# A change to a kernel

A Trainium2 kernel in raw Bass. Each change is traced through the code before it is run; then its result is given, and at the end why.

## The inputs

From the reference program:

~~~python
kernel_name = 'mk_prb_d1_jaxref_r4_5be171'
~~~

The reference program's inputs, by name, type and shape:

~~~text
L0_attn_x: float32 [8, 512, 256]
L0_attn_WQ: float32 [256, 256]
L0_attn_WK: float32 [256, 256]
L0_attn_WV: float32 [256, 256]
L0_attn_WO: float32 [256, 256]
L0_ffn_Wq: float32 [16, 256, 64]
L0_ffn_Wk: float32 [16, 256, 64]
L0_ffn_Wv: float32 [16, 8, 256, 64]
L0_ffn_Wo: float32 [16, 8, 64, 256]
L0_ffn_Wsel_v: float32 [16, 8, 256]
L0_ffn_Wsel_o: float32 [16, 8, 256]
L0_ffn_ln1_g: float32 [256]
L0_ffn_ln1_b: float32 [256]
L0_ffn_ln2_g: float32 [256]
L0_ffn_ln2_b: float32 [256]
L0_ffn_W1: float32 [256, 1024]
L0_ffn_b1: float32 [1024]
L0_ffn_W2: float32 [1024, 256]
L0_ffn_b2: float32 [256]
~~~

## The kernel

This version passes the check below. Parts that the changes do not touch are left out, as marked.

~~~python
from contextlib import ExitStack
import concourse.bass as bass
from concourse import mybir
B, S, D = 8, 512, 256
H = 16
CA = D // H
P, E = 64, 8
F = 1024
NROT = 32
HALF = NROT // 2
EPS = 1e-5
NP = 128
TT = S // NP
KC = D // NP
FC = F // NP
HP = H // 2
# ... lines 17 to 19 left out
STK = 6 * CA
STRIP = 2 * CA
BIG = 1e30
SIG_ONE = 17.4
PAIRS = B * HP
SLOTS = 8
UNITS = 2 * SLOTS
PRO, FIRST, INNER, LAST, TAIL = range(5)
BEHIND = ("R", "AT", "AC", "ON", "U", "UH", "UL", "J", "YA")
AHEAD = ("P", "V", "QK", "ST", "QH", "QL", "SO", "RP", "RS", "PA", "PB", "VN", "SQ", "SK")
PE_FILL = [[("R", 0), ("AT", 0), ("AC", 0)],
# ... lines 31 to 33 left out
           [("J", 3), ("V", 4), ("J", 4)],
           [("V", 5), ("J", 5), ("QK", 0), ("QK", 1)],
           [("J", 6), ("V", 6)],
           [("ST", 0), ("ST", 1), ("V", 7), ("J", 7)]]
# ... lines 38 to 45 left out
DVE_FILL = [[("ON", 0), ("U", 0), ("U", 1)],
            [("U", 2)],
            [("V", 0), ("U", 3), ("V", 1)],
            [("V", 2), ("U", 4), ("V", 3)],
            [("U", 5), ("V", 4), ("U", 6)],
            [("V", 5), ("U", 7), ("QL", 0), ("QL", 1)],
            [("V", 6), ("RECIP", 0)],
            [("V", 7), ("YA", 0)]]
# ... lines 54 to 62 left out
def present(kind, job):
    if job[0] in BEHIND:
        return kind in (INNER, LAST, TAIL)
    if job[0] in AHEAD:
        return kind in (PRO, FIRST, INNER)
    return kind in (FIRST, INNER, LAST)
def fill(kind, table, s):
    return [j for j in table[s] if present(kind, j)]
def fills(kind, table):
    return [j for s in range(SLOTS) for j in fill(kind, table, s)]
W_JOBS = {k: [j for j in fills(k, PE_FILL) if j[0] in ("AT", "AC", "P", "V", "QK")] for k in range(5)}
NW = len(W_JOBS[INNER])
W_BASE = {PRO: 0, FIRST: len(W_JOBS[PRO]), INNER: len(W_JOBS[PRO]) + len(W_JOBS[FIRST]) - NW}
W_BASE[LAST] = W_BASE[INNER]
W_BASE[TAIL] = W_BASE[LAST] + len(W_JOBS[LAST])
def w_at(kind, it, job):
    i = W_BASE[kind] + W_JOBS[kind].index(job)
    return i % 2, it * (NW // 2) + i // 2, it * NW + i
def t_jobs(kind, bank):
    out = []
    for s in range(SLOTS):
        for j in fill(kind, PE_FILL, s):
            if (j[0] == "R" and bank == 0) or j == ("ST", bank):
                out.append(j)
        if kind in (FIRST, INNER, LAST):
# ... lines 88 to 92 left out
for i in range(2):
    T_BASE[PRO, i] = 0
    T_BASE[FIRST, i] = len(T_JOBS[PRO, i])
    T_BASE[INNER, i] = T_BASE[LAST, i] = T_BASE[FIRST, i] + len(T_JOBS[FIRST, i]) - NT[i]
    T_BASE[TAIL, i] = T_BASE[LAST, i] + len(T_JOBS[LAST, i])
def t_at(kind, it, bank, job):
    return it * NT[bank] + T_BASE[kind, bank] + T_JOBS[kind, bank].index(job)
def build(nc, x, wqk, wv, wo, wsel, w_out, w1, w2, b1, rows, ident, ident_h, mask, rope, rank, out):
    f32, bf16, f32r = mybir.dt.float32, mybir.dt.bfloat16, mybir.dt.float32r
    ALU, ACT, AX = mybir.AluOpType, mybir.ActivationFunctionType, mybir.AxisListType
# ... lines 103 to 105 left out
    gv_d = nc.dram_tensor("gv_d", (HP, B, NP, TT * 2 * E), f32).ap()
    go_d = nc.dram_tensor("go_d", (B, HP, 2, E, S), f32).ap()
    a_d = nc.dram_tensor("a_d", (B, HP, 2, CA, S), f32).ap()
    den_d = nc.dram_tensor("den_d", (B, HP, 2, S), f32).ap()
    rden_d = nc.dram_tensor("rden_d", (B, H, S), f32).ap()
    with ExitStack() as ctx:
        def sb(name, shape, dt=f32):
            return ctx.enter_context(nc.sbuf_tensor(name, shape, dt))
        def sem(name):
            return ctx.enter_context(nc.semaphore(name))
        ident_sb = sb("ident_sb", [NP, NP])
# ... lines 117 to 134 left out
        go = sb("go", [NP, E, S])
# ... lines 136 to 166 left out
        best = sb("best", [NP, TT, 2 * H])
        rest = rot[:, 0].rearrange("q t g c -> q g t c")
        pe8 = pt_e[:].rearrange("q j t s -> q (j t) s")
        pc8 = pt_c[:].rearrange("q j t s -> q (j t) s")
        def rows_view(ap):
            return ap.rearrange("q a (c n) -> q (a c) n", n=D)
# ... lines 173 to 179 stand in the diff
        goT_out = pe8[:, 6]
        wsel_sb = vm[:, 0].rearrange("q (k n) -> q k n", k=KC)
        w1_sb = go[:, 0:4].rearrange("q (k a) s -> q k (a s)", k=KC)
        w2_sb = go[:, 4:8].rearrange("q a (c n) -> q (a c) n", n=D)
        hT = pe8
        x_c = x_sb
        s1 = [rows_view(probs[:, 0]), rows_view(pc8[:, 4:6])]
        s1T = probs[:, 1]
        acc = rows_view(pc8[:, 6:8])
# ... lines 189 to 194 left out
        bank = [ctx.enter_context(nc.psum_tensor(f"bank{i}", [NP, S], f32)) for i in range(8)]
        ybank = bank[0:2]
        sbank = bank[2:4]
        tbank = bank[4:6]
        wbank = bank[6:8]
# ... lines 200 to 205 left out
        wq_split = sem("wq_split")
        wv_split = [sem("wv_split0"), sem("wv_split1")]
        wo_split = [sem("wo_split0"), sem("wo_split1")]
        norm_step = sem("norm_step")
# ... lines 210 to 217 stand in the diff
        gates_ready = sem("gates_ready")
        xs_out = sem("xs_out")
        gv_stored = sem("gv_stored")
        go_stored = sem("go_stored")
# ... lines 222 to 256 left out
        resid_ready = sem("resid_ready")
        fin_step = sem("fin_step")
        fin_ready = sem("fin_ready")
# ... lines 260 to 265 stand in the diff
            return 2 * b + 2 if b < B - 1 else 2 * b + 1
        block = ctx.enter_context(nc.Block())
        @block.sync
        def _(sp):
            for dst, src in ((ident_sb[:], ident), (ident_hb[:], ident_h), (mask_sb[:], mask), (rope_sb[:], rope),
                             (rank_sb[:], rank), (b1_sb[:], b1), (wsel_sb, wsel)):
                sp.dma_start(dst, src).then_inc(consts_in, 16)
# ... lines 273 to 282 left out
            load_wq(0)
            for j in range(2):
                load_wv(0, j)
# ... lines 286 to 297 stand in the diff
                if b > 0:
                    store_gates(b - 1)
                if b == 1:
# ... lines 301 to 310 stand in the diff
                sp.dma_start(gv[:].rearrange("q t j e -> q (t j e)"), gv_d[bass.ds(p, 1), bass.ds(b, 1)].rearrange("o r q c -> (o r q) c")).then_inc(gv_in, 16)
            def load_go(p, b, half):
                es = slice(half * E // 2, (half + 1) * E // 2)
                for j in range(2):
                    sp.dma_start(go[j * P:(j + 1) * P, es, :], go_d[bass.ds(b, 1), bass.ds(p, 1), j, es, :].rearrange("o r e s -> (o r) e s").to_broadcast([P, E // 2, S])).then_inc(go_in[half], 16)
# ... lines 316 to 321 left out
            def v_full(kind, it, i):
                sp.wait_ge(w_full, w_at(kind, it, ("V", i))[2] + 1)
            def v_gated(kind, it):
                at, prior, _ = w_at(kind, it, ("V", 7))
                sp.wait_ge(w_free[at], prior + 1)
            def body(p, b, kind, before=None, after=None, weights=False, more=False):
# ... lines 328 to 334 left out
                if before is not None:
                    store_a(*before, kind, it)
                    sp.wait_ge(u_ready, it * E - E // 2)
# ... lines 338 to 342 left out
                if after is not None:
                    v_full(kind, it, 3)
                    load_x(after[1], 0)
                if before is not None:
                    sp.wait_ge(u_ready, it * E)
                load_go(p, b, 1)
                if after is not None:
                    v_full(kind, it, 7)
                    load_x(after[1], 1)
                    v_gated(kind, it)
# ... lines 353 to 359 stand in the diff
            v_gated(PRO, 0)
            load_gv(0, 1)
            def middle(p):
# ... lines 363 to 370 left out
            with sp.Fori(1, HP - 1) as p:
# ... lines 372 to 374 left out
            body(HP - 1, 0, INNER, before=(HP - 2, B - 1), after=(HP - 1, 2))
            middle(HP - 1)
            body(HP - 1, B - 2, INNER, before=(HP - 1, B - 3))
            body(HP - 1, B - 1, LAST, before=(HP - 1, B - 2))
# ... lines 379 to 383 left out
            store_a(HP - 1, B - 1, TAIL, PAIRS - 1)
# ... lines 385 to 387 left out
            sp.wait_ge(wo_split[1], HP)
            sp.dma_start(den_all, den_d.rearrange("b p j s -> (b p j) s")).then_inc(den_in, 16)
            sp.wait_ge(u_ready, E * PAIRS)
            sp.dma_start(w1_sb, w1).then_inc(c_in, 16)
            sp.dma_start(w2_sb, w2).then_inc(c_in, 16)
            def load_aT(b):
                for k in range(KC):
                    sp.dma_start(aT[:, k], a_d[b, k * HP // 2:(k + 1) * HP // 2].rearrange("p j c s -> (p j c) s")).then_inc(aT_in, 16)
                    sp.dma_start(rden_b[:, k], rden_d[b, k * HP:(k + 1) * HP].unsqueeze(1).to_broadcast([HP, CA, S])).then_inc(aT_in, 16)
# ... lines 397 to 399 left out
            sp.wait_ge(o_done, E * PAIRS)
# ... lines 401 to 412 left out
        def _(pool):
# ... lines 414 to 418 left out
            def halves(high, low, src, zeros, step, done):
                nc.gpsimd.tensor_tensor(high, src, zeros, ALU.add).then_inc(wsplit_step, 1)
# ... lines 421 to 430 left out
            def split_wo(p, j):
                pool.wait_ge(st_in[j], 32 * p + 32)
                es = slice(j * E // 2, (j + 1) * E // 2)
                halves(wo_h[:, es].rearrange("q (a e) d -> q a (e d)", a=2), wo_l[:, es].rearrange("q (a e) d -> q a (e d)", a=2),
                       st[:, j].rearrange("q (a n) -> q a n", a=2),
                       zero_hb[:, None, :].to_broadcast([NP, 2, S]), 5 * p + 4 + j, wo_split[j])
            def split_x(b):
# ... lines 438 to 447 stand in the diff
                n = it + 1 if kind != PRO else 0
                def step(k):
                    pool.wait_ge(pool_step, n * 5 + k)
# ... lines 451 to 462 left out
                def do(job):
                    name, e = job
                    if name == "VC":
# ... lines 466 to 468 left out
                        nc.gpsimd.tensor_tensor(v_sb[:].rearrange("q t j c -> q (t j c)"), v_next[:].rearrange("q t j c -> q (t j c)"), zero_hb[:], ALU.add).then_inc(vc_ready, 1)
                    elif name == "VA":
# ... lines 471 to 473 left out
                        nc.gpsimd.tensor_tensor(va[:, :, :, 0:CA], va_next[:], zero_hb[:, 0:TT * 2 * CA].rearrange("q (t j c) -> q t j c", t=TT, j=2), ALU.add).then_inc(vc_ready, 1)
                    elif name == "UL":
                        of = it - 1 if kind != TAIL else it
                        pool.wait_ge(uh_done, of * E + e + 1)
                        nc.gpsimd.tensor_tensor(u_l[:, e % 2], uf[:, e % 2], u_h.bitcast(f32)[:, e % 2], ALU.subtract).then_inc(ul_done, 1)
                    elif name == "RD":
# ... lines 480 to 482 left out
                        nc.gpsimd.tensor_tensor(rden_w[:].rearrange("q t j c -> q (t j) c"), rden[:].rearrange("q t j -> q (t j)").unsqueeze(2).to_broadcast([NP, TT * 2, P]),
                                                zero_hb[:].rearrange("q (t c) -> q t c", c=P), ALU.add).then_inc(rden_wide, 1)
                    elif name == "RP":
# ... lines 486 to 491 left out
                        nc.gpsimd.tensor_tensor(rot[:, 3], c, cos, ALU.mult).then_inc(pool_step, 1)
                    elif name == "RS":
                        step(1)
                        nc.gpsimd.tensor_tensor(a, rot[:, 0], rot[:, 1], ALU.subtract)
                        nc.gpsimd.tensor_tensor(c, rot[:, 2], rot[:, 3], ALU.add).then_inc(rope_ready, 1)
                    elif name == "PA":
                        nc.gpsimd.tensor_tensor(part[:, :, :, 0, :], src, zeros, ALU.add).then_inc(pool_step, 1)
                        step(2)
                        nc.gpsimd.tensor_tensor(rest, src, part[:, :, :, 0, :], ALU.subtract).then_inc(pool_step, 1)
                    elif name == "PB":
                        step(3)
                        nc.gpsimd.tensor_tensor(part[:, :, :, 1, :], rest, zeros, ALU.add).then_inc(pool_step, 1)
# ... lines 504 to 507 left out
                    elif name == "SQ":
                        step(5)
                        nc.gpsimd.tensor_tensor(sq[:, :, 0:3, :], pq[:, :, 0:1, :].to_broadcast([NP, 2 * TT, 3, CA]),
                                                zero_hb[:, 0:6 * TT * CA].rearrange("q (g s c) -> q g s c", s=3, c=CA), ALU.add)
# ... lines 512 to 517 left out
                for s in range(SLOTS):
                    for job in fill(kind, POOL_FILL, s):
                        do(job)
                    if wv_next and s == SLOTS - 2:
                        split_wq(p + 1)
                    if wo_now and s == SLOTS - 2:
                        pool.wait_ge(o_done, (it - 1) * E + E // 2)
                        split_wo(p, 0)
                if wo_now:
                    pool.wait_ge(o_done, it * E)
                    split_wo(p, 1)
                if wv_next:
                    for j in range(2):
# ... lines 531 to 536 stand in the diff
            body(INNER, B - 2, 0, wv_next=True)
            body(INNER, B - 1)
            with pool.Fori(1, HP - 1) as p:
                body(INNER, p * B, p, wo_now=True)
# ... lines 541 to 544 left out
            body(INNER, PAIRS - B, HP - 1, wo_now=True)
# ... lines 546 to 548 left out
            body(TAIL, PAIRS - 1)
            pool.wait_ge(c_in, 64)
            for b in range(B):
                pool.wait_ge(acc_ready, b + 1)
                nc.gpsimd.tensor_tensor(acc, acc, rows_sb[:, 2:3, :].to_broadcast([NP, TT, D]), ALU.mult).then_inc(fin_step, 1)
                pool.wait_ge(fin_step, 2 * b + 1)
                nc.gpsimd.tensor_tensor(acc, acc, rows_sb[:, 3:4, :].to_broadcast([NP, TT, D]), ALU.add).then_inc(fin_step, 1)
# ... lines 556 to 559 left out
                nc.gpsimd.tensor_tensor(fin, acc, x_c[b % 2], ALU.add).then_inc(fin_ready, 1)
        @block.tensor
        def _(pe):
            pe.wait_ge(consts_in, 7 * 16)
            pe.wait_ge(zeroed, 3)
            def turn_in(b):
# ... lines 566 to 578 stand in the diff
                    for t in (2 * i, 2 * i + 1):
                        for k in range(KC):
                            mm = nc.tensor.matmul(bank[2 + i][:, (t % 2) * D:(t % 2 + 1) * D], y_sb[:, b, k, t * NP:(t + 1) * NP], wsel_sb[:, k, :], start=k == 0, stop=k == KC - 1)
# ... lines 582 to 599 stand in the diff
                for lh, ll, rh, rl in chunks:
                    for lhs, rhs in ((lh, rh), (lh, rl), (ll, rh)):
                        n += 1
                        last = nc.tensor.matmul(out, lhs, rhs, start=n == 1, stop=n == 3 * len(chunks))
                return last
            def scores(s, n, first=False):
# ... lines 606 to 609 left out
                if s % 2 == 0:
                    for i, (q, k) in enumerate(((q_h, k_h), (q_h, k_l), (q_l, k_h))):
                        for j in range(2):
                            rows_j = slice(j * P, (j + 1) * P)
                            mm = nc.tensor.matmul(sbank[j][:], q[rows_j, qs], k[rows_j, :], start=i == 0, stop=i == 2)
                            if i == 2:
                                mm.then_inc(s_full, 1)
# ... lines 617 to 620 left out
            def body(kind, it):
                n = it + 1 if kind != PRO else 0
                of = it if kind == TAIL else it - 1
                def w_bank(job):
                    at, prior, _ = w_at(kind, it, job)
                    if kind != PRO or W_JOBS[PRO].index(job) > 1:
                        pe.wait_ge(w_free[at], prior)
                    return wbank[at]
                def t_bank(i, job):
                    if kind != PRO:
                        pe.wait_ge(t_free[i], t_at(kind, it, i, job))
                    return tbank[i]
                def turn(s):
                    for j in range(2):
                        o = t_bank(j, ("turn", s))
                        pe.wait_ge(exp_done, it * UNITS + 2 * s + j + 1)
                        for c in range(TT if s % 2 == 0 else s // 2 + 1):
                            mm = nc.tensor.transpose(o[:, c * NP:(c + 1) * NP], probs[:, s % 2, j, c * NP:(c + 1) * NP], ident_sb[:])
                        mm.then_inc(t_full[j], 1)
# ... lines 640 to 654 left out
                def turn_heads(i):
                    o = w_bank(("QK", i))
                    pe.wait_ge(rope_ready, n + 1)
                    for t in range(TT):
                        mm = nc.tensor.transpose(o[:, t * NP:(t + 1) * NP], raw[:, t, i * NP:(i + 1) * NP], ident_sb[:])
                    mm.then_inc(w_full, 1)
                def turn_stack(i):
                    o = t_bank(i, ("ST", i))
                    pe.wait_ge(stack_ready, n + 1)
                    for g in range(2):
                        for t in range(TT):
                            mm = nc.tensor.transpose(o.bitcast(bf16)[0:STK, (g * TT + t) * NP:(g * TT + t + 1) * NP],
                                                     stack[:, 2 * i + g, t].rearrange("q s c -> q (s c)"), ident_hb[:])
                    mm.then_inc(t_full[i], 1)
                def turn_rden():
                    o = t_bank(0, ("R", 0))
                    pe.wait_ge(rden_wide, of + 1)
                    for t in range(TT):
                        mm = nc.tensor.transpose(o[:, t * NP:(t + 1) * NP], rden_w[:, t].rearrange("q j c -> q (j c)"), ident_sb[:])
                    mm.then_inc(t_full[0], 1)
# ... lines 675 to 680 left out
                def attend():
# ... lines 682 to 684 left out
                    for k in range(TT):
                        for j in range(2):
                            mm = nc.tensor.matmul(o[j * P:(j + 1) * P, :], v_sb[:, k, j, :], pt_e[:, j, k, :], start=k == 0, stop=k == TT - 1)
                    mm.then_inc(w_full, 1)
                def attend_causal():
# ... lines 690 to 692 left out
                    for k in range(TT):
                        for j in range(2):
                            mm = nc.tensor.matmul(o[j * STRIP:(j + 1) * STRIP, k * NP:S], va[:, k, j, :], pt_c[:, j, k, k * NP:S], start=k == 0, stop=k == TT - 1,
                                                  skip_group_check=True)
                    mm.then_inc(w_full, 1)
                def mix(e):
                    pe.wait_ge(uh_done, of * E + e + 1)
                    pe.wait_ge(ul_done, of * E + e + 1)
# ... lines 701 to 704 left out
                    for i in range(KC):
                        c = slice(i * NP, (i + 1) * NP)
                        for k, (w, u) in enumerate(((wo_h, u_h), (wo_h, u_l), (wo_l, u_h))):
                            mm = nc.tensor.matmul(ybank[i][:], w[:, e, c], u[:, e % 2], start=e == 0 and k == 0, stop=e == E - 1 and k == 2,
                                                  skip_group_check=True)
                    mm.then_inc(o_done, 1)
                def do(job):
                    name, i = job
                    if name == "P":
                        project(i)
                    elif name == "V":
                        values(i)
                    elif name == "QK":
                        turn_heads(i)
                    elif name == "ST":
                        turn_stack(i)
                    elif name == "R":
                        turn_rden()
                    elif name == "AT":
                        attend()
                    elif name == "AC":
                        attend_causal()
                    else:
                        mix(i)
                def heads_ready():
                    for i in range(2):
                        at, prior, _ = w_at(kind, it, ("QK", i))
                        pe.wait_ge(w_free[at], prior + 1)
                    pe.wait_ge(qk_high, 2 * n + 2)
                def stack_turned():
                    for i in range(2):
                        if kind == FIRST:
                            pe.wait_ge(t_free[i], t_at(PRO, 0, i, ("ST", i)) + 1)
                        elif kind == INNER or kind == LAST:
                            pe.wait_ge(t_free[i], t_at(INNER, it, i, ("ST", i)) + 1 - NT[i])
                if kind in (PRO, TAIL):
# ... lines 741 to 746 stand in the diff
                for s in range(SLOTS):
                    if s == 0:
                        stack_turned()
                    if s < SLOTS - 1:
                        scores(s + 1, it)
                    elif kind != LAST:
                        heads_ready()
                        scores(0, n)
                    for job in fill(kind, PE_FILL, s):
# ... lines 756 to 761 stand in the diff
            body(LAST, PAIRS - 1)
            body(TAIL, PAIRS - 1)
            pe.wait_ge(y_free, PAIRS + 1)
            pe.wait_ge(exp_done, PAIRS * UNITS)
            for i in range(2):
                at, prior, _ = w_at(TAIL, PAIRS - 1, (("AT", "AC")[i], 0))
# ... lines 768 to 770 left out
            pe.wait_ge(t_free[0], t_at(TAIL, PAIRS - 1, 0, ("R", 0)) + 1)
# ... lines 772 to 775 left out
            def turn_y(b):
                for i in range(2):
                    o = c_bank(f"y{i}", b)
                    for t in (2 * i, 2 * i + 1):
                        for k in range(KC):
                            mm = nc.tensor.transpose(o[:, (t % 2) * D + k * NP:(t % 2) * D + (k + 1) * NP], y_sb[:, b, k, t * NP:(t + 1) * NP], ident_sb[:])
                    mm.then_inc(c_full[f"y{i}"], 1)
            def turn_s1(b):
                pe.wait_ge(s1_ready, b + 1)
                for k in range(KC):
                    o = c_bank(f"w{k}", s1T_at(b))
                    for t in range(TT):
                        mm = nc.tensor.transpose(o[:, t * NP:(t + 1) * NP], s1[b % 2][:, t, k * NP:(k + 1) * NP], ident_sb[:])
                    mm.then_inc(c_full[f"w{k}"], 1)
            def hidden(b, f):
# ... lines 791 to 794 left out
                for k in range(KC):
                    mm = nc.tensor.matmul(o[:], w1_sb[:, k, f * NP:(f + 1) * NP], s1T[:, k, :], start=k == 0, stop=k == KC - 1)
                mm.then_inc(c_full[f"f{f % 2}"], 1)
            def rows_of(name, at, lhs, w, chunks):
                for i in range(2):
                    o = c_bank(f"{name}{i}", at)
                    for t in (2 * i, 2 * i + 1):
                        for k in range(chunks):
                            mm = nc.tensor.matmul(o[:, (t % 2) * D:(t % 2 + 1) * D], lhs[:, k, t * NP:(t + 1) * NP], w[:, k, :], start=k == 0, stop=k == chunks - 1)
                    mm.then_inc(c_full[f"{name}{i}"], 1)
# ... lines 805 to 820 left out
        def _(act):
            act.wait_ge(consts_in, 7 * 16)
            nc.scalar.activation(primer[:, 0:1], ident_sb[0:1, 0:1], ACT.Copy).then_inc(a_stored, 16)
            def roots(n):
                act.wait_ge(var_ready, n + 1)
                nc.scalar.activation(root[:], var[:], ACT.Sqrt).then_inc(root_ready, 1)
            def turned_in(b):
# ... lines 828 to 861 stand in the diff
                    act.wait_ge(nmax_ready, n * UNITS + 2 * s + j + 1)
                    kw = {"accum_out": den[:, qt, j:j + 1]} if s % 2 == 0 else {}
                    nc.scalar.activation(probs[:, s % 2, j, 0:w], sbank[j][:, 0:w], ACT.Exp, bias=nmax[:, 2 * s + j:2 * s + j + 1], **kw).then_inc(exp_done, 1)
            def body(kind, it):
                n = it + 1 if kind != PRO else 0
                of = it if kind == TAIL else it - 1
                def turned(s):
                    qt = s // 2
                    m = TT if s % 2 == 0 else qt + 1
                    dst = pt_e if s % 2 == 0 else pt_c
                    for j in range(2):
                        act.wait_ge(t_full[j], t_at(kind, it, j, ("turn", s)) + 1)
                        nc.scalar.activation(dst[:, j, 0:m, qt * NP:(qt + 1) * NP], tbank[j][:, 0:m * NP].rearrange("q (c m) -> q c m", m=NP),
                                             ACT.Copy).then_inc(t_free[j], 1)
# ... lines 876 to 879 left out
                def do(job):
                    name, i = job
                    if name == "P":
                        o, free = w_filled(job)
                        if i == 0 and kind != PRO:
                            act.wait_ge(stack_ready, n)
                        nc.scalar.activation(raw[:, i, :], o[:, 0:NPROJ], ACT.Copy).then_inc(free, 1)
                    elif name == "QH":
                        o, _ = w_filled(("QK", i))
                        nc.scalar.activation((q_h, k_h)[i][:], o[:], ACT.Copy, scale=(P ** -0.5, 1.0)[i]).then_inc(qk_high, 1)
                    elif name == "SO":
                        act.wait_ge(t_full[i], t_at(kind, it, i, ("ST", i)) + 1)
                        nc.scalar.activation(stackT[:, 2 * i:2 * i + 2, :], tbank[i].bitcast(bf16)[0:STK, :].rearrange("q (g s) -> q g s", g=2),
                                             ACT.Copy, scale=(CA ** -0.5, 1.0)[i]).then_inc(t_free[i], 1)
                    elif name == "AT":
                        o, free = w_filled(job)
                        nc.scalar.activation(oo[:, 0], o[:], ACT.Copy).then_inc(free, 1)
                    elif name == "AC":
                        o, free = w_filled(job)
                        act.wait_ge(a_stored, 64 * of + 16)
                        nc.scalar.activation(a_out[:], o[0:2 * STRIP, :], ACT.Copy).then_inc(free, 1)
                    else:
                        act.wait_ge(u_ready, of * E + i + 1)
                        act.wait_ge(o_done, of * E + i - 1) if kind == TAIL or i > 1 else None
                        nc.scalar.activation(u_h[:, i % 2], uf[:, i % 2], ACT.Copy).then_inc(uh_done, 1)
                if kind in (PRO, TAIL):
# ... lines 906 to 911 stand in the diff
                    if s < SLOTS - 1:
                        exps(s + 1, it)
                    elif kind != LAST:
                        exps(0, n)
                    for job in fill(kind, ACT_FILL, s):
# ... lines 917 to 922 stand in the diff
            body(LAST, PAIRS - 1)
            body(TAIL, PAIRS - 1)
            def s1_out(b):
                for k in range(KC):
                    act.wait_ge(c_full[f"w{k}"], s1T_at(b) + 1)
                    nc.scalar.activation(s1T[:, k, :], cbank[f"w{k}"][:], ACT.Copy).then_inc(c_free[f"w{k}"], 1)
# ... lines 929 to 942 left out
        def _(dve):
# ... lines 944 to 947 left out
            def made(ins):
                nonlocal nb
                nb += 1
                ins.then_inc(norm_step, 1)
                dve.wait_ge(norm_step, nb)
            def normalize(dst, src, n):
                for t in range(TT):
                    last = nc.vector.bn_stats(stats[:, t, :], src(t))
                made(last)
                for t in range(TT):
                    last = nc.vector.bn_aggr(mv[:, t, :], stats[:, t, :])
                made(last)
                nc.vector.tensor_scalar(var[:], mv[:, :, 1], EPS, None, ALU.add).then_inc(var_ready, 1)
                dve.wait_ge(root_ready, n + 1)
                made(nc.vector.reciprocal(rstd[:], root[:]))
                made(nc.vector.tensor_tensor(root[:], var[:], rstd[:], ALU.mult))
                made(nc.vector.tensor_tensor(root[:], root[:], rstd[:], ALU.mult))
                made(nc.vector.tensor_scalar(root[:], root[:], -0.5, 1.5, ALU.mult, ALU.add))
                made(nc.vector.tensor_tensor(rstd[:], rstd[:], root[:], ALU.mult))
                for t in range(TT):
                    last = nc.vector.tensor_scalar(dst[:, t, :], src(t), mv[:, t, 0:1], rstd[:, t:t + 1], ALU.subtract, ALU.mult)
                return last
# ... lines 970 to 1008 stand in the diff
                for j in range(2):
                    dve.wait_ge(s_full, n * UNITS + 2 * s + j + 1)
                    nc.vector.tensor_reduce(nmax[:, 2 * s + j:2 * s + j + 1], sbank[j][:, 0:w], AX.X, ALU.max, negate=True).then_inc(nmax_ready, 1)
            def body(kind, it):
                n = it + 1 if kind != PRO else 0
                of = it if kind == TAIL else it - 1
# ... lines 1015 to 1018 left out
                def v_gate(i):
                    j, t = V_ORDER[i]
                    o, free, count = w_filled(("V", i))
                    if i == 0:
                        dve.wait_ge(gv_in, 16 * n + 16)
                        if kind != PRO:
                            dve.wait_ge(vc_ready, 2 * n)
                    g = gv[:, t, j:j + 1, :].to_broadcast([NP, P, E])
                    m = vm[:, i % 2].rearrange("q (c e) -> q c e", e=E)
                    nc.vector.tensor_tensor(m, o[:].rearrange("q (c e) -> q c e", e=E), g, ALU.mult).then_inc(free, 1)
                    dve.wait_ge(free, count)
                    nc.vector.tensor_reduce(v_next[:, t, j, :], m, AX.X, ALU.add).then_inc(v_ready, 1)
                def do(job):
                    name, i = job
                    if name == "V":
                        v_gate(i)
                    elif name == "QL":
                        o, free, _ = w_filled(("QK", i))
                        dve.wait_ge(qk_high, 2 * n + i + 1)
                        if i == 0:
                            last = nc.vector.scalar_tensor_tensor(q_l[:], o[:], P ** -0.5, q_h.bitcast(f32)[:], ALU.mult, ALU.subtract)
                        else:
                            last = nc.vector.tensor_tensor(k_l[:], o[:], k_h.bitcast(f32)[:], ALU.subtract)
                        last.then_inc(free, 1)
                    elif name == "RECIP":
                        dve.wait_ge(exp_done, it * UNITS + 14)
                        if kind != FIRST:
                            dve.wait_ge(rden_wide, it)
                        nc.vector.reciprocal(rden[:].rearrange("q t j -> q (t j)"), den[:].rearrange("q t j -> q (t j)")).then_inc(rden_ready, 1)
                    elif name == "ON":
                        _, free, count = w_filled(("AT", 0))
                        dve.wait_ge(free, count)
                        r = t_at(kind, it, 0, ("R", 0)) + 1
                        dve.wait_ge(t_full[0], r)
                        nc.vector.tensor_tensor(oo[:, 1], oo[:, 0], tbank[0][:], ALU.mult).then_inc(t_free[0], 1)
                        dve.wait_ge(t_free[0], r)
                    elif name == "U":
                        if i % 4 == 0:
                            dve.wait_ge(go_in[i // 4], 32 * of + 32)
                        if i > 1 or kind == TAIL:
                            dve.wait_ge(ul_done, of * E + i - 1)
                        nc.vector.tensor_tensor(uf[:, i % 2], oo[:, 1], go[:, i], ALU.mult).then_inc(u_ready, 1)
                    else:
                        dve.wait_ge(o_done, of * E + E)
                        b = (it + 7) & 7 if kind == INNER else of % B
                        for k in range(KC):
# ... lines 1065 to 1075 stand in the diff
                        row_max(s + 1, it)
                    elif kind != LAST:
                        row_max(0, n)
                    for job in fill(kind, DVE_FILL, s):
                        do(job)
            body(PRO, 0)
# ... lines 1082 to 1085 left out
            body(TAIL, PAIRS - 1)
            def row(i):
                return rows_sb[:, i:i + 1, :].to_broadcast([NP, TT, D])
            def first_norm(b, n):
# ... lines 1090 to 1093 left out
                last = normalize(s1[b % 2], lambda t: cbank[f"y{t // 2}"][:, (t % 2) * D:(t % 2 + 1) * D], n)
                made(last)
                for i in range(2):
                    nc.vector.memset(primer[:, 3 + i:4 + i], 0.0).then_inc(c_free[f"y{i}"], 1)
                made(nc.vector.tensor_tensor(s1[b % 2], s1[b % 2], row(0), ALU.mult))
                nc.vector.tensor_tensor(s1[b % 2], s1[b % 2], row(1), ALU.add).then_inc(s1_ready, 1)
            def with_bias(b):
# ... lines 1101 to 1103 left out
                made(nc.vector.tensor_tensor(s1[b % 2], s1[b % 2], row(4), ALU.add))
# ... lines 1105 to 1108 left out
            for b in range(B):
# ... lines 1110 to 1113 left out
                nc.vector.tensor_tensor(aT[:], aT[:], rden_b[:], ALU.mult).then_inc(aT_ready, 1)
# ... lines 1115 to 1122 left out
                for i in range(2):
                    dve.wait_ge(c_full[f"w{i}"], wo_at(b) + 1)
                    last = nc.vector.tensor_tensor(x_c[b % 2][:, 2 * i:2 * i + 2, :], cbank[f"w{i}"][:].rearrange("q (t d) -> q t d", t=2), x_c[b % 2][:, 2 * i:2 * i + 2, :], ALU.add)
                    last.then_inc(c_free[f"w{i}"], 1)
# ... lines 1127 to 1168 left out
~~~

## The check

Each version is built for the chip and then run in the instruction-level simulator with its race detector on. The run must end, and the outputs must be finite and agree with the reference within bounds. A version can fail by a data race, a semaphore race, a deadlock, NaN or inf, wrong values, a read of memory that it has not written, or a refusal by the build. The simulator fills memory that was never written with NaN and refuses most reads of bytes that still belong to an earlier tile. The race detector takes semaphore waits and drains, with what follows from them, as order. Queue order serves between TensorE's matmuls and transposes, except in the row-tile case below; on another engine it does not order a compute instruction's write after an earlier compute instruction's read, whatever the distance. It also counts as data races, when nothing orders them, two engines on one PSUM bank and 32-partition quadrant, reads included; two matmuls from different row tiles of one tiling mode into one bank and quadrant; and two Pool instructions in which different Q7 cores both read or both write the same 16 partitions, the cores being counted from each operand's start partition. A wait on an engine's compute instruction covers its earlier compute instructions. Most reads of SBUF or PSUM bytes last written under another tensor's name are refused, padding included.

## Change 1, to the kernel above

~~~diff
--- before.py
+++ after.py
@@ -173,7 +173,7 @@
         x_sb = [rows_view(pc8[:, 2 * i:2 * i + 2]) for i in range(2)]
         xn = [rows_view(pc8[:, 4 + 2 * i:6 + 2 * i]) for i in range(2)]
         logit = [rows_view(go[:, 2 * i:2 * i + 2]) for i in range(2)]
-        sig, level = rows_view(go[:, 4:6]), rows_view(go[:, 6:8])
+        sig = [rows_view(go[:, 4 + 2 * i:6 + 2 * i]) for i in range(2)]
         pick, two = rows_view(pe8[:, 0:2]), rows_view(pe8[:, 2:4])
         gv_out = pe8[:, 4].rearrange("q (p t n) -> q p t n", p=HP, t=TT)
         go_out = pe8[:, 5].rearrange("q (t n) -> q t n", t=TT)
@@ -210,8 +210,11 @@
         xn_ready = sem("xn_ready")
         var_ready = sem("var_ready")
         root_ready = sem("root_ready")
-        a_full = [sem(f"a_full{i}") for i in range(5)]
-        a_free = [sem(f"a_free{i}") for i in range(5)]
+        a_full = [sem(f"a_full{i}") for i in range(4)]
+        a_free = [sem(f"a_free{i}") for i in range(4)]
+        clip_ready = sem("clip_ready")
+        chosen = sem("chosen")
+        gate_step = sem("gate_step")
         xh_ready = sem("xh_ready")
         xl_ready = sem("xl_ready")
         sig_ready = sem("sig_ready")
@@ -260,6 +263,10 @@
         out_stored = sem("out_stored")
         cbank = {"w0": bank[6], "w1": bank[7], "y0": bank[2], "y1": bank[3],
                  "f0": bank[4], "f1": bank[5], "z0": bank[0], "z1": bank[1]}
+        def turn_at(k, b):
+            return max(0, 2 * b - 1) if k == 1 else b
+        def gates_at(b):
+            return 2 * b + 2 if b < B - 1 else 2 * b + 1
         def s1T_at(b):
             return max(0, 2 * b - 1)
         def wo_at(b):
@@ -286,12 +293,11 @@
             def store_gates(b):
                 sp.wait_ge(gates_ready, b + 1)
                 sp.dma_start(gv_d[:, b].rearrange("p q c -> q p c"), gv_out.rearrange("q p t n -> q p (t n)")).then_inc(gv_stored, 16)
-                sp.wait_ge(a_free[4], b + 1)
+                sp.wait_ge(a_free[1], gates_at(b) + 1)
                 sp.dma_start(go_d[b].rearrange("p j e s -> (p j e) s"), goT_out).then_inc(go_stored, 16)
             for b in range(B):
                 if b + 2 < B:
                     sp.wait_ge(xn_ready, b + 1)
-                    sp.wait_ge(a_full[1], b + 1)
                     load_x_rows(b + 2)
                 sp.wait_ge(xl_ready, b + 1)
                 sp.dma_start(xs_d[b].rearrange("h q c -> q h c"), xx.bitcast(f32)[:].rearrange("q h l k c -> q h (l k c)")).then_inc(xs_out, 16)
@@ -301,10 +307,7 @@
                     for j in range(2):
                         sp.wait_ge(wv_split[j], 1)
                         load_wo(0, j)
-            store_gates(B - 1)
             sp.wait_ge(xs_out, 16 * B)
-            sp.wait_ge(gv_stored, 16 * B)
-            sp.wait_ge(go_stored, 16 * B)
             def load_x(b, half):
                 sp.dma_start(xx.bitcast(f32)[:, half].rearrange("q l k c -> q (l k c)"), xs_d[bass.ds(b, 1), half].rearrange("o q c -> (o q) c")).then_inc(x_in[half], 16)
             def load_gv(p, b):
@@ -353,7 +356,11 @@
                     load_gv(*after)
             for half in range(2):
                 load_x(0, half)
+            sp.wait_ge(gv_stored, 16)
             load_gv(0, 0)
+            store_gates(B - 1)
+            sp.wait_ge(gv_stored, 16 * B)
+            sp.wait_ge(go_stored, 16 * B)
             for half in range(2):
                 v_full(PRO, 0, 4 * half + 3)
                 load_x(1, half)
@@ -438,10 +445,26 @@
                 pool.wait_ge(xh_ready, b + 1)
                 nc.gpsimd.tensor_tensor(xx[:, :, 1].rearrange("q h k c -> q k h c"), y_sb[:, b].rearrange("q k (h c) -> q k h c", h=2),
                                         xx.bitcast(f32)[:, :, 0].rearrange("q h k c -> q k h c"), ALU.subtract).then_inc(xl_ready, 1)
+            def clip(b):
+                pool.wait_ge(sig_ready, b + 1)
+                nc.gpsimd.tensor_scalar(logit[b % 2], logit[b % 2], SIG_ONE, None, ALU.min).then_inc(clip_ready, 1)
+            def gates(b):
+                pool.wait_ge(chosen, b + 1)
+                nc.gpsimd.tensor_tensor(pick, pick, two, ALU.add).then_inc(gate_step, 1)
+                if b > 0:
+                    pool.wait_ge(gv_stored, 16 * b)
+                    pool.wait_ge(a_full[1], gates_at(b - 1) + 1)
+                pool.wait_ge(gate_step, b + 1)
+                nc.gpsimd.tensor_tensor(gv_out.rearrange("q p t n -> q t p n"), sig[b % 2][:, :, 0:H * E].rearrange("q t (p n) -> q t p n", p=HP),
+                                        pick[:, :, 0:H * E].rearrange("q t (p n) -> q t p n", p=HP), ALU.mult)
+                nc.gpsimd.tensor_tensor(go_out, sig[b % 2][:, :, H * E:], pick[:, :, H * E:], ALU.mult).then_inc(gates_ready, 1)
             early = {0: lambda: split_wq(0), 1: lambda: split_wv(0, 0), 2: lambda: split_wv(0, 1),
                      3: lambda: split_wo(0, 0), 4: lambda: split_wo(0, 1)}
             for b in range(B):
                 split_x(b)
+                clip(b)
+                if b > 0:
+                    gates(b - 1)
                 if b in early:
                     early[b]()
             def body(kind, it, p=None, wv_next=False, wo_now=False):
@@ -531,6 +554,7 @@
                         pool.wait_ge(w_full, w_at(kind, it, ("V", 5 + 2 * j))[2] + 1)
                         split_wv(p + 1, j)
             body(PRO, 0)
+            gates(B - 1)
             body(FIRST, 0)
             with pool.Fori(1, B - 2) as b:
                 body(INNER, b)
@@ -566,13 +590,13 @@
                 pe.wait_ge(xn_ready, b + 1)
                 for k in range(KC):
                     if b > 0:
-                        pe.wait_ge(a_free[k], b)
+                        pe.wait_ge(a_free[k], turn_at(k, b))
                     for t in range(TT):
                         mm = nc.tensor.transpose(bank[k][:, t * NP:(t + 1) * NP], xn[b % 2][:, t, k * NP:(k + 1) * NP], ident_sb[:])
                     mm.then_inc(a_full[k], 1)
             def gate_logits(b):
                 for k in range(KC):
-                    pe.wait_ge(a_free[k], b + 1)
+                    pe.wait_ge(a_free[k], turn_at(k, b) + 1)
                 for i in range(2):
                     if b > 0:
                         pe.wait_ge(a_free[2 + i], b)
@@ -582,18 +606,16 @@
                     mm.then_inc(a_full[2 + i], 1)
             def turn_gates(b):
                 pe.wait_ge(gates_ready, b + 1)
-                if b > 0:
-                    pe.wait_ge(a_free[4], b)
+                pe.wait_ge(a_free[1], gates_at(b))
                 for t in range(TT):
-                    mm = nc.tensor.transpose(bank[4][:, t * NP:(t + 1) * NP], go_out[:, t, :], ident_sb[:])
-                mm.then_inc(a_full[4], 1)
+                    mm = nc.tensor.transpose(bank[1][:, t * NP:(t + 1) * NP], go_out[:, t, :], ident_sb[:])
+                mm.then_inc(a_full[1], 1)
             for b in range(B):
                 turn_in(b)
                 gate_logits(b)
                 if b > 0:
                     turn_gates(b - 1)
-            turn_gates(B - 1)
-            for free in a_free:
+            for free in a_free[2:4]:
                 pe.wait_ge(free, B)
             def three(out, chunks):
                 n = 0
@@ -741,6 +763,7 @@
                     for job in fills(kind, PE_FILL):
                         do(job)
                     if kind == PRO:
+                        turn_gates(B - 1)
                         heads_ready()
                         scores(0, 0, first=True)
                     return
@@ -756,6 +779,8 @@
                         do(job)
                     turn(s)
             body(PRO, 0)
+            pe.wait_ge(a_free[0], B)
+            pe.wait_ge(a_free[1], 2 * B)
             body(FIRST, 0)
             with pe.Fori(1, PAIRS - 1) as it:
                 body(INNER, it)
@@ -828,34 +853,33 @@
                 if b > 0:
                     act.wait_ge(xs_out, 16 * b)
                 for k in range(KC):
-                    act.wait_ge(a_full[k], b + 1)
+                    act.wait_ge(a_full[k], turn_at(k, b) + 1)
                     nc.scalar.activation(y_sb[:, b, k, :], bank[k][:], ACT.Copy)
                     last = nc.scalar.activation(xx[:, :, 0, k, :], bank[k][:].rearrange("q (h c) -> q h c", h=2), ACT.Copy)
                     last.then_inc(a_free[k], 1)
-                act.wait_ge(a_free[1], b + 1)
+                act.wait_ge(a_free[1], turn_at(1, b) + 1)
                 nc.scalar.activation(primer[:, 1:2], ident_sb[0:1, 0:1], ACT.Copy).then_inc(xh_ready, 1)
             def logits_out(b):
+                if b > 1:
+                    act.wait_ge(gates_ready, b - 1)
                 for i in range(2):
                     act.wait_ge(a_full[2 + i], b + 1)
                     nc.scalar.activation(logit[b % 2][:, 2 * i:2 * i + 2, :], bank[2 + i][:].rearrange("q (t n) -> q t n", t=2), ACT.Copy).then_inc(a_free[2 + i], 1)
                 act.wait_ge(a_free[3], b + 1)
-                if b > 0:
-                    act.wait_ge(gates_ready, b)
-                nc.scalar.activation(sig, logit[b % 2], ACT.Sigmoid).then_inc(sig_ready, 1)
+                nc.scalar.activation(sig[b % 2], logit[b % 2], ACT.Sigmoid).then_inc(sig_ready, 1)
             def gates_out(b):
-                act.wait_ge(a_full[4], b + 1)
+                act.wait_ge(a_full[1], gates_at(b) + 1)
                 if b > 0:
                     act.wait_ge(go_stored, 16 * b)
-                nc.scalar.activation(goT_out, bank[4][:], ACT.Copy).then_inc(a_free[4], 1)
+                nc.scalar.activation(goT_out, bank[1][:], ACT.Copy).then_inc(a_free[1], 1)
             roots(0)
             for b in range(B):
+                turned_in(b)
+                logits_out(b)
                 if b + 1 < B:
                     roots(b + 1)
-                turned_in(b)
-                logits_out(b)
                 if b > 0:
                     gates_out(b - 1)
-            gates_out(B - 1)
             def exps(s, n):
                 qt, w = s // 2, S if s % 2 == 0 else (s // 2 + 1) * NP
                 for j in range(2):
@@ -906,6 +930,7 @@
                     for job in fills(kind, ACT_FILL):
                         do(job)
                     if kind == PRO:
+                        gates_out(B - 1)
                         exps(0, 0)
                     return
                 for s in range(SLOTS):
@@ -917,6 +942,7 @@
                         do(job)
                     turned(s)
             body(PRO, 0)
+            act.wait_ge(go_stored, 16 * B)
             body(FIRST, 0)
             with act.Fori(1, PAIRS - 1) as it:
                 body(INNER, it)
@@ -970,39 +996,33 @@
             def norm_in(b):
                 dve.wait_ge(xa_in[b % 2], 16 * (b // 2) + 16)
                 if b > 1:
-                    dve.wait_ge(a_full[1], b - 1)
+                    dve.wait_ge(a_full[1], turn_at(1, b - 2) + 1)
                 normalize(xn[b % 2], lambda t: x_sb[b % 2][:, t, :], b).then_inc(xn_ready, 1)
             def choose(b):
-                for i in range(2):
-                    dve.wait_ge(a_free[2 + i], b + 1)
-                scores8 = level.rearrange("q t (g e) -> q (t g) e", e=E)
+                level = logit[b % 2]
+                groups = level.rearrange("q t (g e) -> q (t g) e", e=E)
                 one = pick.rearrange("q t (g e) -> q (t g) e", e=E)
                 other = two.rearrange("q t (g e) -> q (t g) e", e=E)
                 top = best[:].rearrange("q t g -> q (t g)")
                 wide = [NP, TT * 2 * H, E]
                 top_b = top.unsqueeze(2).to_broadcast(wide)
                 rank_b = rank_sb[:, None, :].to_broadcast(wide)
-                made(nc.vector.tensor_scalar(level, logit[b % 2], SIG_ONE, None, ALU.min))
+                dve.wait_ge(clip_ready, b + 1)
                 for dst in (one, other):
-                    made(nc.vector.tensor_reduce(top, scores8, AX.X, ALU.max))
-                    made(nc.vector.tensor_tensor(dst, scores8, top_b, ALU.is_equal))
+                    made(nc.vector.tensor_reduce(top, groups, AX.X, ALU.max))
+                    if b > 0 and dst is one:
+                        dve.wait_ge(gates_ready, b)
+                    made(nc.vector.tensor_tensor(dst, groups, top_b, ALU.is_equal))
                     made(nc.vector.tensor_tensor(dst, dst, rank_b, ALU.mult))
                     made(nc.vector.tensor_reduce(top, dst, AX.X, ALU.max))
-                    made(nc.vector.tensor_tensor(dst, dst, top_b, ALU.is_equal))
+                    last = nc.vector.tensor_tensor(dst, dst, top_b, ALU.is_equal)
                     if dst is one:
+                        made(last)
                         made(nc.vector.scalar_tensor_tensor(level, pick, -BIG, level, ALU.mult, ALU.add))
-                made(nc.vector.tensor_tensor(pick, pick, two, ALU.add))
-                dve.wait_ge(sig_ready, b + 1)
-                if b > 0:
-                    dve.wait_ge(gv_stored, 16 * b)
-                    dve.wait_ge(a_full[4], b)
-                nc.vector.tensor_tensor(gv_out.rearrange("q p t n -> q t p n"), sig[:, :, 0:H * E].rearrange("q t (p n) -> q t p n", p=HP),
-                                        pick[:, :, 0:H * E].rearrange("q t (p n) -> q t p n", p=HP), ALU.mult)
-                nc.vector.tensor_tensor(go_out, sig[:, :, H * E:], pick[:, :, H * E:], ALU.mult).then_inc(gates_ready, 1)
+                last.then_inc(chosen, 1)
             norm_in(0)
-            for b in range(B):
-                if b + 1 < B:
-                    norm_in(b + 1)
+            for b in range(B - 1):
+                norm_in(b + 1)
                 choose(b)
             def row_max(s, n):
                 w = S if s % 2 == 0 else (s // 2 + 1) * NP
@@ -1065,11 +1085,20 @@
                             y = y_sb[:, bass.ds(b, 1), k, :].rearrange("q o s -> q (o s)")
                             last = nc.vector.tensor_tensor(y, ybank[k][:], y, ALU.add)
                         last.then_inc(y_free, 1)
-                if kind in (PRO, TAIL):
+                if kind == TAIL:
                     for job in fills(kind, DVE_FILL):
                         do(job)
-                    if kind == PRO:
-                        row_max(0, 0)
+                    return
+                if kind == PRO:
+                    jobs = fills(kind, DVE_FILL)
+                    for job in jobs:
+                        if job[0] == "V":
+                            do(job)
+                    choose(B - 1)
+                    for job in jobs:
+                        if job[0] != "V":
+                            do(job)
+                    row_max(0, 0)
                     return
                 for s in range(SLOTS):
                     if s < SLOTS - 1:
~~~

### Trace

1. Hunks in order.
- `sig` becomes two buffers in `go[:, 4:8]`; `level` is dropped.
- Semaphores: `a_full`/`a_free` shrink to 4; `clip_ready`, `chosen` and `gate_step` are new.
- `turn_at` and `gates_at` index shared uses of `bank[1]`.
- SP: `store_gates` waits `a_free[1]`; the `a_full[1]` wait before `load_x_rows` goes; the last gate store moves after `load_gv(0, 0)`.
- Pool: `clip` and `gates` take over work from DVE; `gates(B - 1)` runs after `body(PRO, 0)`.
- PE: gate transposes move from bank 4 to bank 1; the last one ends the PRO body; the `a_free[0]`/`a_free[1]` waits move before FIRST.
- ACT: double-buffered `sig`, `roots` later, `gates_out(B - 1)` at the end of PRO, a `go_stored` wait before FIRST.
- DVE: `choose` works in place on `logit`; `choose(B - 1)` moves into PRO, where all V jobs now precede it and all other jobs follow it.

2. Counts on `bank[1]`. PE order is turn_in(0), turn_in(1), turn_gates(0), turn_in(2), turn_gates(1), and so on. The 0-based uses are 0, 1, 2, 3, 4. `turn_at(1, b)` gives 0, 1, 3; `gates_at` gives 2, 4. With B = 8, turn_gates(6) is use 14 and `gates_at(6)` = 14; turn_gates(7) is use 15 and `gates_at(7)` = 15. ACT frees in that same order. The count closes with `pe.wait_ge(a_free[1], 2 * B)`.

3. `logit` and `sig` reuse. ACT fills `logit[b % 2]`, waits `a_free[3]`, and writes `sig[b % 2]`. Pool clips only after `sig_ready` b+1, so the sigmoid has read the unclipped values. DVE edits `level` after `clip_ready` b+1. For b = 2 ACT waits `gates_ready` ≥ 1, which follows `chosen` 1 and the Pool reads of `sig[0]`. The operands are SBUF fp32 on Pool, with no PSUM. Closed.

4. `pick`, `two` and `best`. DVE writes `pick` after `gates_ready` b, so the earlier Pool reads are finished. The last `is_equal` increments only `chosen`; could the next reduce overwrite `best` while it is read? Between two early `choose` calls, `normalize` waits through `made` on later DVE instructions, covering it. Before `choose(B - 1)`, `dve.wait_ge(free, count)` in `v_gate` does so. Closed.

5. Early loop progress. DVE runs norm_in(0), norm_in(1), choose(0), norm_in(2). ACT runs roots(0), turned_in(0), logits_out(0), roots(1), turned_in(1), logits_out(1), roots(2), gates_out(0). choose(0) needs only roots(1) and clip(0); gates(0) then releases turn_gates(0), and gates_out(0) follows. norm_in(2) needs roots(2), which stands before gates_out(0). turn_in(2) needs `a_free[1]` ≥ 3, given by gates_out(0). No cycle there; a middle trip repeats this.

6. `load_x_rows(b + 2)` after `xn_ready` b+1 only: `x_sb` is `pc8[:, 0:4]` and `xn` is `pc8[:, 4:8]`, so the PE reads of `xn` are not touched. Closed.

7. First gate load: SP waits `gv_stored` ≥ 16 before `load_gv(0, 0)`. Store 1 starts only after Pool's gates(1), which itself waits `gv_stored` 16, so partial counts of two stores cannot mix there. DVE's first V can therefore start without the last store.

8. DVE order inside PRO. The old order is `fills(PRO, DVE_FILL)` with absent jobs removed: V0, V1, V2, V3, V4, V5, QL0, QL1, V6, V7. The table rows are `("V", 5), ("U", 7), ("QL", 0), ("QL", 1)`, then `("V", 6)`, then `("V", 7)`. The new first loop runs `if job[0] == "V": do(job)`, hence V0 to V7, then `choose(B - 1)`, then QL0 and QL1. Does anything before V6 need QL?

9. PE order inside PRO, from the printed rows: V5, QK0, QK1, V6, ST0, ST1, V7 (J is in BEHIND and absent). Banks go by `i % 2` over `W_JOBS`, which contains P, V and QK, so ST does not count. If QK0 has index i, QK1 has i+1, V6 has i+2 and V7 has i+3. V6 thus takes QK0's bank and V7 takes QK1's. `w_at` returns prior = index // 2 at `it` = 0, so V6's prior is i // 2 + 1, which includes the release of QK0.

10. Who releases QK0? ACT's QH says `o, _ = w_filled(("QK", i))` and increments only `qk_high`. DVE's QL ends with `last.then_inc(free, 1)`. PE's `heads_ready` waits `w_free[at]` ≥ prior+1 for QK, which agrees that QL supplies that count. `w_bank` waits `pe.wait_ge(w_free[at], prior)` for every PRO job past index 1, and V6 is far past it.

11. Trip by hand. After DVE V5, PE writes QK0 and QK1 and ACT runs QH0 and QH1. PE reaches V6 and waits for QK0's release on `w_free[at]`. DVE is in `v_gate(6)`, waiting through `w_filled(("V", 6))` for V6. QL0 stands after V7 and `choose(B - 1)` in DVE's queue, and the Trainium skill gives VectorE's queue as strict FIFO. PE waits for QL0, QL0 stands behind V6, and V6 waits for PE. No other engine increments `w_free` for QK.

12. The body of `values(i)` is left out, as is `w_filled`. That V takes its bank by `w_bank` is implied by V standing in `W_JOBS` and by SP's `w_free` waits for V7 through the same `w_at`. Without the wait, V6 would overwrite QK0 before QL0 reads it, so the order would still be wrong, but the counted protocol points to a hang.

13. Remaining places. Pool's gates(B - 1) needs `chosen` B, which sits behind V6 and V7 on DVE, so it never runs; PE's turn_gates(B - 1) and SP's last store stay blocked too. Separately, ACT guards `pt_e` in FIRST with `go_stored` 16·B only, while `gv_out` is `pe8[:, 4]` and is read by a store counted on `gv_stored`. The first `turned(0)` writes `pt_e[:, 1, 0]`, those very bytes. That possible race comes only after PRO, so it is never met.

14. Ranking: the cycle QK0's bank → PE V6 → DVE V6 → QL0 is met on every schedule in PRO, ahead of the possible `gv_out` race in FIRST. The forecast is that execution stops in the prologue with PE and DVE waiting on each other.

Verdict before the run: it deadlocks (chance of passing: 4 in 100).

### Result

The version deadlocked.

~~~text
DeadlockException: Deadlock detected!
simulate(): machine quiescent with 48 timeline(s) still parked — deadlock:
  core 0 I-130: parked on SemWait { wait: SyncWait { sync_type: semaphore, id: 131, ant_name: Some("gates_ready"), wait_mode: sem_ge_imm, wait_value: Some(8), wait_reg: None }, receive_overhead_ns: 0 }
  core 0 I-2289: parked on SemWait { wait: SyncWait { sync_type: semaphore, id: 141, ant_name: Some("w_free0"), wait_mode: sem_ge_imm, wait_value: Some(6), wait_reg: None }, receive_overhead_ns: 29 }
~~~

## Trying a fix

Step 11 found this fault. `w_free0` parked at 6 fits PE's V6 waiting for QK0's release, which only QL0 supplies; the `gates_ready` 8 wait is SP's last store, starved behind it as in step 13. Mended too is step 13's unguarded `gv_out` read: ACT before FIRST needs `gv_stored`.

~~~diff
--- before.py
+++ after.py
@@ -943,4 +943,5 @@
                     turned(s)
             body(PRO, 0)
+            act.wait_ge(gv_stored, 16 * B)
             act.wait_ge(go_stored, 16 * B)
             body(FIRST, 0)
@@ -1091,12 +1092,7 @@
                     return
                 if kind == PRO:
-                    jobs = fills(kind, DVE_FILL)
-                    for job in jobs:
-                        if job[0] == "V":
-                            do(job)
+                    for job in fills(kind, DVE_FILL):
+                        do(job)
                     choose(B - 1)
-                    for job in jobs:
-                        if job[0] != "V":
-                            do(job)
                     row_max(0, 0)
                     return
~~~

DVE now runs QL0 and QL1 between V5 and V6, so both banks are released before PE needs them, and `choose(B - 1)` still follows every V. It needs only the last clip and earlier gates; `turn_gates(B - 1)` and `row_max(0, 0)` come later. The added ACT wait reaches exactly 128 and orders the last `gv_out` read before `pt_e` is written. The remaining risk is an alias or a wait in left-out lines that the deadlock hid. Chance of passing: 82 in 100.

The patched version passed the check.

The pass confirms the reordered VectorE jobs; the patched version was not run on a chip. The patch cures the cycle and keeps `choose(B - 1)` in `PRO`, now after both QL jobs. "unguarded `gv_out` read" is not proven: no run tested the ACT wait alone, and `go_stored` likely covered the read already, so it may be redundant. Tying 6 to V6 needs four P jobs. Their table rows are left out, but each P job writes one `raw[:, i, :]` and `turn_heads` reads `raw` for `t in range(TT)`, which implies four.

## Why change 1 failed

A job that takes a rotating bank needs the bank's previous release, so that release must not stand behind a job waiting for the new fill. Before the change, VectorE ran QL0 and QL1 between V5 and V6, in line with PE's QK0, QK1, V6. The rule comes from the code's waits and the Trainium skill's statement that VectorE's queue is strict FIFO; a chip would hang too (not run).

The trace in hindsight. The forecast was right, by the right cause. Steps 8 to 11 decided it. Step 11 is loose in one detail, "After DVE V5, PE writes QK0": QK0 is two jobs after V4, so its bank needs V4's release, while V5's gates QK1. The cycle is unaffected. Step 1 is wrong that the last gate transpose "ends the PRO body": `heads_ready()` and `scores(0, 0, first=True)` follow it.

Step 12 inferred that `values(i)` waits through `w_bank`; the parked `w_free0` wait likely settles that. Step 13's possible `gv_out` race was never reached in the failing run, and the patched version adds a `gv_stored` wait there, so its pass does not show whether the race was real. Step 13 left out the strongly ordered semaphore writes that the Trainium skill describes: if both SP stores use all 16 engines, as their 128 partitions suggest, `go_stored` also follows the earlier gates store.

To carry over. When one engine's jobs are reordered against another's while they share rotating PSUM banks, list both orders and check for each bank wait that the release it needs does not stand behind a job that waits, directly or through other engines, for the fill that this wait holds back.
